# A change to a kernel

A Trainium2 kernel in raw Bass for eight cores. Each change is traced through the code before it is run; then its result is given, and at the end why.

## The inputs

The reference program's inputs, by name, type and shape, before any split over the cores:

~~~text
L0_attn_x: float32 [2, 8192, 1024]
L0_attn_Wq: float32 [1024, 1024]
L0_attn_bq: float32 [1024]
L0_attn_Wk: float32 [1024, 1024]
L0_attn_bk: float32 [1024]
L0_attn_We: float32 [16, 200, 20]
L0_attn_Wr: float32 [16, 200, 20]
L0_attn_Wc: float32 [40, 64]
L0_attn_bc: float32 [64]
L0_attn_Wo: float32 [1024, 1024]
L0_attn_bo: float32 [1024]
L0_ffn_w_gate: float32 [2816, 1024]
L0_ffn_w_up: float32 [2816, 1024]
L0_ffn_w_down: float32 [1024, 2816]
L1_attn_Wi: float32 [1024, 1024]
L1_attn_Wf: float32 [1024, 1024]
L1_attn_Wg: float32 [1024, 1024]
L1_attn_conv_i: float32 [1024, 4]
L1_attn_conv_f: float32 [1024, 4]
L1_attn_g_norm_weight: float32 [1024]
L1_attn_Wo: float32 [1024, 1024]
L1_ffn_We: float32 [8, 1024, 1024]
L1_ffn_be: float32 [8, 1024]
L1_ffn_Wg: float32 [1024, 8]
L1_ffn_bg: float32 [8]
~~~

## The kernel

This version passes the check below. Parts that the changes do not touch are left out, as marked.

~~~python
import numpy as np
import concourse.bass as bass
import concourse.mybir as mybir
from concourse.alu_op_type import AluOpType
from concourse.bass_utils import run_bass_kernel_spmd
F32 = mybir.dt.float32
BF16 = mybir.dt.bfloat16
F16 = mybir.dt.float16
I32 = mybir.dt.int32
AF = mybir.ActivationFunctionType
AX = mybir.AxisListType
ALU = AluOpType
D = 1024
KC = D // 128
H = 16
DKH = 64
LOWR = 20
LEN = 200
LEN2 = LEN - 128
IFF = 2816
ICH = IFF // 128
NEXP = 8
WARM = 128
SIXTH = float(np.float32(1.0 / 6.0) * np.float32(1.0 + 2.0 ** -22))
# ... lines 25 to 36 left out
def build_program(T_MAIN):
    TP = WARM + T_MAIN
    NT = TP // 128
    NTM = T_MAIN // 128
    GRA = _split(TP, 512)
    GRM = _split(T_MAIN, 512)
    NSL = _split(IFF, 512)
    nc = bass.Bass("TRN2", target_bir_lowering=False)
    pin = {}
    def din(name, shape):
        pin[name] = nc.dram_tensor(name, list(shape), F32, kind="ExternalInput").ap()
    din("xin", (TP, D)); din("xg", (LEN, D)); din("mwarm", (128, 1))
# ... lines 49 to 53 left out
    din("Wifg", (KC * 128, 3 * D)); din("Wo1", (128, KC * D))
    din("conv_i", (128, KC * 4)); din("conv_f", (128, KC * 4))
    din("gnw", (128, KC))
    din("WeE", (NEXP * 128, KC * D)); din("beE", (128, D))
    din("WgE", (128, KC * NEXP)); din("bgE", (1, NEXP))
    yout = nc.dram_tensor("y", [T_MAIN, D], F32, kind="ExternalOutput").ap()
    s_scr = nc.dram_tensor("s_scr", [TP, D], F32, kind="Internal").ap()
    wd_scr = nc.dram_tensor("wd_scr", [128, ICH * D], BF16, kind="Internal").ap()
# ... lines 62 to 67 stand in the diff
    def alloc(group, name, shape, dtype=F32):
        g = nc.sbuf_tensor(name, list(shape), dtype)
        groups.setdefault(group, []).append(g)
        return g.__enter__()
    def free_group(group):
        for g in reversed(groups.pop(group)):
            g.__exit__(None, None, None)
    sems = {}
    def sm(name):
        if name not in sems:
            sems[name] = nc.semaphore(name).__enter__()
        return sems[name]
    def wt(e, name, v):
        if v > 0:
            e.wait_ge(sm(name), v)
    pp = [nc.psum_tensor("pp%d" % i, [128, 512], F32).__enter__() for i in range(8)]
# ... lines 84 to 95 left out
    wg1_sb = alloc("AB", "wg1_sb", (128, KC * NEXP), BF16)
    R = 3
# ... lines 98 to 120 left out
    free_group("W1")
# ... lines 122 to 125 left out
    free_group("A2")
    free_group("A")
    HR = 3
# ... lines 129 to 134 left out
    xst = alloc("B", "xst", (128, D), BF16)
    xr = [alloc("B", "xr%d" % i, (128, D)) for i in range(2)]
    free_group("B")
    free_group("AB")
    NB = 2 * NTM + NEXP - 1
# ... lines 140 to 146 left out
    xn1T = alloc("D", "xn1T", (128, KC * TP), BF16)
    wim = [alloc("D", "wim%d" % i, (128, D), BF16) for i in range(3)]
# ... lines 149 to 151 left out
    be8 = alloc("D", "be8", (NEXP, D), BF16)
    ohb = alloc("D", "ohb", (NEXP, NB), BF16)
    tok_i = alloc("D", "tok_i", (128, NB), I32)
    alp_s = alloc("D", "alp_s", (128, NB))
    exp_i = alloc("D", "exp_i", (1, NB), I32)
# ... lines 157 to 161 left out
    rmsv = alloc("D", "rmsv", (128, NTM))
    yb = [xbuf2[:, 512 * i:512 * (i + 1)] for i in range(3)]
    xsT = xbuf2[:, 1536:2048].bitcast(BF16)
# ... lines 165 to 170 stand in the diff
    rev8 = alloc("E1", "rev8", (128, NEXP))
    thr = alloc("E1", "thr", (128, NTM))
    io_r = alloc("E1", "io_r", (128, 128))
    io_b = alloc("E1", "io_b", (128, NB))
# ... lines 175 to 199 left out
    ge7 = alloc("E1", "ge7", (128, NB * (NEXP - 1)))
    ex_f = alloc("E1", "ex_f", (128, NB))
    al12 = alloc("E1", "al12", (128, NC))
    al_h = alloc("E1", "al_h", (128, NC), BF16)
    al_l = alloc("E1", "al_l", (128, NC), BF16)
    a_all = alloc("E1", "a_all", (128, NC * 128), BF16)
    b_eq = alloc("E1", "b_eq", (128, NC * NB), BF16)
    b_all = alloc("E1", "b_all", (128, NC * 4 * NB), BF16)
# ... lines 208 to 214 stand in the diff
        p = PARTS.index((g, w))
        if EM0 <= m < EM0 + EMN and p > 0:
            return 13 * (m - EM0) + p - 1
        return None
    def by_dram(k):
        return k // 5 < EM0 + EMN
    def og_count(k, par):
        return sum(1 for j in range(par, k + 1, 3) if j % 5 > 0 and by_dram(j))
    HB = [(0, 1024), (1024, 1024), (2048, 768)]
    NPRE = 8
    GP = 2
# ... lines 226 to 228 left out
    units += [("X", 0, 0), ("X", 1, 0)]
    for t in range(NT):
        units.append(("H", t, 0))
        if t + 2 < NT:
            units.append(("X", t + 2, 0))
        units += [("H", t, 1), ("H", t, 2)]
    NU = len(units)
    at = {u: i for i, u in enumerate(units)}
    def width(i):
        kind, a, b = units[min(i, NU - 1)]
        return HB[b][1] if kind in ("H", "V") else D
# ... lines 240 to 248 left out
    def blocks(ap, c=128):
        return ap.rearrange("p (j c) -> p j c", c=c)
    def seg(j2, c, base, w):
        return blocks(j2[:, :], c)[:, :, base:base + w]
# ... lines 253 to 261 left out
    GRL = [(0, WARM)] + [(WARM + 512 * i, 512) for i in range(T_MAIN // 512)]
    def o_count(k):
        return 4 * (k // 5) + k % 5
    TB = [pp[6][:, :].bitcast(BF16), pp[7][:, :].bitcast(BF16)]
# ... lines 266 to 278 left out
    for t in range(NT):
# ... lines 280 to 286 left out
        if t + 2 < NT:
            jobs.append(("u", at[("X", t + 2, 0)]))
# ... lines 289 to 291 left out
    jn = {j: n for n, j in enumerate(jobs)}
# ... lines 293 to 297 left out
    def sp_program(e):
        e.dma_start(out=xbuf2[0:128, 0:D], in_=pin["xg"][0:128, :]).then_inc(sm("xg_ld"), 16)
        e.dma_start(out=xbuf2[0:LEN2, D:2 * D], in_=pin["xg"][128:LEN, :]).then_inc(sm("xg_ld"), 16)
        def unit_load(i):
            if i >= NU:
                return
            kind, a, b = units[i]
            if kind not in ("W", "V"):
                return
            if kind == "W":
                src = pin[("wg_nat", "wu_nat")[a]][128 * b:128 * (b + 1), :]
            else:
                src = pin["wd_nat"][128 * a:128 * (a + 1), HB[b][0]:HB[b][0] + HB[b][1]]
            wt(e, "u_round", i - R + 1)
            e.dma_start(out=ubuf[i % R][:, 0:width(i)], in_=src).then_inc(sm("w_ld%d" % (i % R)), 16)
        def v_store(i):
# ... lines 314 to 317 left out
            e.wait_ge(sm("tj_out"), jn[("u", i)] + 1)
            e.dma_start(out=blocks(wd_scr[:, :], D)[:, 8 * b:8 * b + n, 128 * a:128 * (a + 1)],
                        in_=blocks(vst[:, 0:128 * n])).then_inc(sm("vst_st"), 16)
        def x_load(n):
            t = n % NT
            e.dma_start(out=XB[n % 2], in_=pin["xin"][128 * t:128 * (t + 1), :]).then_inc(sm("x_ld%d" % (n % 2)), 16)
        for i in range(R):
            unit_load(i)
        e.dma_start(out=mwarm_sb[:], in_=pin["mwarm"][:]).then_inc(sm("mwarm_ld"), 16)
        e.dma_start(out=bc_sb[:], in_=pin["bc"][:]).then_inc(sm("bc_ld"), 16)
# ... lines 328 to 352 left out
        def s_load(t):
            e.dma_start(out=s_b[t % 2][:], in_=s_scr[128 * t:128 * (t + 1), :]).then_inc(sm("s_ld%d" % (t % 2)), 16)
            e.dma_start(out=xr[t % 2][:], in_=pin["xin"][128 * t:128 * (t + 1), :]).then_inc(sm("xr_ld%d" % (t % 2)), 16)
# ... lines 356 to 358 left out
        def xn1_store(t):
            e.wait_ge(sm("tj_out"), jn[("x1", t)] + 1)
            e.dma_start(out=blocks(xn1_scr[:, :], TP)[:, :, 128 * t:128 * (t + 1)],
                        in_=blocks(xst[:, :])).then_inc(sm("xn1_st"), 16)
# ... lines 363 to 369 left out
        for t in range(NT):
# ... lines 371 to 373 left out
            if t >= 4:
                xn1_store(t - 4)
            if t >= 3:
                xn1_rows(t - 3)
                e.wait_ge(sm("x1_st%d" % ((t - 3) % 2)), 16 * ((t - 3) // 2 + 1))
# ... lines 379 to 385 stand in the diff
        e.dma_start(out=gnw_sb[:], in_=pin["gnw"][:]).then_inc(sm("conv_ld"), 16)
        def xn1T_load(g):
            go, gn = GRL[g]
# ... lines 389 to 411 stand in the diff
            m, o = k // 5, T_MAIN * (k // 5) + GRL[k % 5][0] - WARM
            e.wait_ge(sm("o_full"), o_count(k))
            e.dma_start(out=oT_scr[:, o:o + 512], in_=slg[k % 3][:]).then_inc(sm("og_st%d" % (k % 3)), 16)
# ... lines 415 to 419 left out
        for m in range(EM0 + EMN):
            for g, w in PARTS:
                if w == 0:
                    og_store(5 * m + g - 2)
                b = block_after(m, g, w)
# ... lines 425 to 438 stand in the diff
            e.dma_start(out=XB[T % 2], in_=x1_scr[WARM + 128 * T:WARM + 128 * (T + 1), :]).then_inc(
                sm("xd_ld%d" % (T % 2)), 16)
            if T >= 2:
# ... lines 442 to 448 left out
    def act_program(e):
        def unit_cut(i):
            e.wait_ge(sm("u_norm"), i + 1)
            if i >= R:
                e.wait_ge(sm("tj_mm"), jn[("u", i - R)] + 1)
# ... lines 454 to 462 left out
        def x_norm(t):
            e.wait_ge(sm("ln0_b"), t + 1)
            if t > 0:
                e.wait_ge(sm("tj_mm"), jn[("xn", t - 1)] + 1)
            e.activation(out=xnbf[:], in_=XB[t % 2], func=AF.Identity, bias=ln_ab[:, 2 * t + 1:2 * t + 2],
                         scale=ln_ab[:, 2 * t:2 * t + 1]).then_inc(sm("xnbf_full"), 1)
        def out(job):
            n = jn[job]
            what, i = job
            src, w = TB[bank(n)], D
            e.wait_ge(sm("tj_mm"), n + 1)
# ... lines 474 to 477 left out
            if what == "xn":
                dst = blocks(xnT[i % 2][:, :])
            elif what == "q" or what == "k":
# ... lines 481 to 490 stand in the diff
                if kind == "W":
                    dst = seg((wgT, wuT)[a], IFF, 128 * b, 128)
                elif kind == "V":
                    v = v_no(i)
                    wt(e, "vst_st", 16 * v)
                    dst = blocks(vst[:, 0:w])
                elif kind == "X":
                    wt(e, "gu_mm", 6 * (a - 1))
                    dst = blocks(xqT[a % 2][:, :])
                else:
                    wt(e, "d_mm", 2 * (a - HR + 1))
                    dst = blocks(hqT[a % HR][:, HB[b][0]:HB[b][0] + w])
            e.activation(out=dst, in_=blocks(src[:, 0:w]), func=AF.Copy).then_inc(sm("tj_out"), 1)
        def q_square(t):
            for n in range(2):
                e.wait_ge(sm("q_mm"), 2 * t + n + 1)
                wt(e, "q_ss", t)
                e.activation(out=sq_t[:, 512 * n:512 * (n + 1)], in_=pp[n][:], func=AF.Square).then_inc(sm("q_sq"), 1)
        def k_square(t):
            for n in range(2):
                e.wait_ge(sm("k_mm"), 2 * t + n + 1)
                wt(e, "k_ss", t)
# ... lines 513 to 522 left out
        def s_out(t, n):
            e.wait_ge(sm("s_mm"), 2 * t + n + 1)
            wt(e, "s_st", 16 * t)
# ... lines 526 to 536 left out
        for half, blk in enumerate((ablk, bblk)):
            e.wait_ge(sm("fill"), 3)
            e.wait_ge(sm("ab_mm"), half + 1)
            for par in range(2):
                e.activation(out=blocks(blk[64 * par:64 * (par + 1), :])[:, :, 64 * par:64 * (par + 1)],
                             in_=blocks(pp[4 + half][64 * par:64 * (par + 1), :], DKH),
# ... lines 543 to 551 left out
        def head_root(t):
            e.wait_ge(sm("q_ss"), t + 1)
            e.wait_ge(sm("k_ss"), t + 1)
            wt(e, "kn_full", t)
# ... lines 556 to 591 left out
        def h_silu(t, s):
# ... lines 593 to 597 left out
            e.wait_ge(sm("gu_mm"), 6 * t + s + 1)
            e.activation(out=ubuf[i % R][:, c:c + n], in_=pp[2 * (s % GP)][:, 0:n], func=AF.Silu).then_inc(sm("h_silu"), 1)
        def unit_src(i):
            kind, a, b = units[i]
# ... lines 602 to 616 left out
        def ln1_norm(t):
            e.wait_ge(sm("ln1_b"), t + 1)
            if t > 0:
                e.wait_ge(sm("tj_mm"), jn[("x1", t - 1)] + 1)
# ... lines 621 to 692 left out
        def part_out(m, g, w):
# ... lines 694 to 703 left out
            e.wait_ge(sm(nm + "_mm"), k + 1)
# ... lines 705 to 722 left out
        def gates(k):
            gn = GRL[k % 5][1]
            e.wait_ge(sm("conv_i"), 3 * (k + 1))
            e.activation(out=ci[k % 3][:, 0:gn], in_=ci[k % 3][:, 0:gn], func=AF.Silu).then_inc(sm("i_silu"), 1)
            e.wait_ge(sm("conv_f"), 3 * (k + 1))
            e.activation(out=cf[k % 2][:, 0:gn], in_=cf[k % 2][:, 0:gn], func=AF.Sigmoid).then_inc(sm("f_sig"), 1)
# ... lines 729 to 734 left out
        def xs_out(b):
# ... lines 736 to 739 left out
            e.activation(out=xsT, in_=TB[1], func=AF.Copy).then_inc(sm("xsT_full"), 1)
# ... lines 741 to 772 left out
    def dve_program(e):
# ... lines 774 to 784 left out
        def inc(ins):
            ins.then_inc(sm("q_step"), 1)
            step[0] += 1
# ... lines 788 to 796 left out
        def ln_finish(p, slot, nm, i):
# ... lines 798 to 801 left out
            e.tensor_scalar(out=b, in0=mv[0:p, 0:1], scalar1=a, scalar2=-1.0, op0=ALU.mult,
                            op1=ALU.mult).then_inc(sm(nm + "_b"), 1)
            return a, b
        def unit_ready(i):
            kind, t, j = units[i]
# ... lines 807 to 811 left out
            else:
                for s in (2 * j, 2 * j + 1):
# ... lines 814 to 816 left out
                    e.tensor_tensor(out=part, in0=part, in1=pp[2 * (s % GP) + 1][:, 0:n],
                                    op=ALU.mult).then_inc(sm("h_mul"), 1)
                e.wait_ge(sm("h_mul"), 6 * t + 2 * j + 2)
            wt(e, "u_full", i - R + 1)
        def unit_step(i, norm=True, rounding=True):
            F, r = width(i), i % R
# ... lines 823 to 845 left out
            if norm:
                e.wait_ge(sm("q_step"), n0)
                e.tensor_tensor(out=blocks(ubuf[r][:, 0:F], 16), in0=blocks(ubuf[r][:, 0:F], 16),
                                in1=each16(uam[i % 2], nb), op=ALU.mult).then_inc(sm("u_norm"), 1)
# ... lines 850 to 854 left out
        for i, p in ((0, 128), (1, LEN2)):
# ... lines 856 to 860 left out
            e.tensor_scalar(out=(qn_bf, kn_bf)[i][0:p, :], in0=x, scalar1=a, scalar2=b,
                            op0=ALU.mult, op1=ALU.add).then_inc(sm("xng_full"), 1)
# ... lines 863 to 871 left out
        for t in range(NT):
# ... lines 873 to 887 left out
            for c, (nm, dst) in enumerate((("q", qn_bf), ("k", kn_bf))):
                if t > 0:
                    e.wait_ge(sm("tj_mm"), jn[(nm, t - 1)] + 1)
                for n in range(2):
                    ins = e.tensor_tensor(out=blocks(dst[:, 512 * n:512 * (n + 1)], DKH),
# ... lines 893 to 895 left out
                ins.then_inc(sm(nm + "n_full"), 1)
# ... lines 897 to 905 left out
        for i in range(NWA, NU):
            unit_step(i)
            kind, t, j = units[i]
# ... lines 909 to 921 left out
        def conv(m, g):
            k, (go, gn) = 5 * m + g, GRL[g]
            for tap in range(3):
                for raw, cb, csb, nm in ((rawi, ci, conv_i_sb, "i"), (rawf, cf, conv_f_sb, "f")):
# ... lines 926 to 934 left out
                    e.scalar_tensor_tensor(out=cb[k % ring][:, 0:gn], in0=raw[k % 2][:, tap:tap + gn],
                                           scalar=csb[:, 4 * m + tap:4 * m + tap + 1], in1=cb[k % ring][:, 0:gn],
                                           op0=ALU.mult, op1=ALU.add).then_inc(sm("conv_" + nm), 1)
# ... lines 938 to 940 left out
        def gate_scan(k):
            gn = GRL[k % 5][1]
            e.wait_ge(sm("i_silu"), k + 1)
            e.wait_ge(sm("f_sig"), k + 1)
            e.scalar_tensor_tensor(out=ci[k % 3][:, 0:gn], in0=cf[k % 2][:, 0:gn], scalar=-1.0,
                                   in1=ci[k % 3][:, 0:gn], op0=ALU.add, op1=ALU.mult).then_inc(sm("gate"), 1)
# ... lines 947 to 952 left out
            e.tensor_tensor_scan(out=ci[k % 3][:, 0:gn], data0=cf[k % 2][:, 0:gn], data1=ci[k % 3][:, 0:gn],
                                 initial=init, op0=ALU.mult, op1=ALU.add).then_inc(sm("scan"), 1)
            e.wait_ge(sm("scan"), k + 1)
            e.tensor_copy(out=hc[:, k % 2:k % 2 + 1], in_=ci[k % 3][:, gn - 1:gn]).then_inc(sm("hc"), 1)
        def gated(k):
# ... lines 958 to 961 left out
            if by_dram(k):
                dst = slg[k % 3][:]
            else:
                e.wait_ge(sm("e_mm"), 2 * NB)
                dst = oT[:, T_MAIN * m + o:T_MAIN * m + o + 512]
            e.scalar_tensor_tensor(out=dst, in0=ci[k % 3][:], scalar=ngnw[:, m:m + 1], in1=slg[k % 3][:],
                                   op0=ALU.mult, op1=ALU.mult).then_inc(sm("o_full"), 1)
# ... lines 969 to 979 left out
        inc(e.tensor_reduce(out=zm1[:], in_=zb(z_sb[:, :]), axis=AX.X, op=ALU.max))
        chk()
        for zs, zm, oh in ((z_sb, zm1, oh1), (z2, zm2, oh2)):
            inc(e.tensor_tensor(out=zb(w8[:, :]), in0=zb(zs[:, :]), in1=over(zm), op=ALU.is_ge))
            chk()
            inc(e.tensor_tensor(out=zb(w8[:, :]), in0=zb(w8[:, :]), in1=each_t(rev8), op=ALU.mult))
            chk()
            inc(e.tensor_reduce(out=first[:], in_=zb(w8[:, :]), axis=AX.X, op=ALU.max))
# ... lines 988 to 990 left out
            if oh is oh1:
                inc(e.scalar_tensor_tensor(out=z2[:], in0=oh1[:], scalar=-1e30, in1=z_sb[:], op0=ALU.mult,
                                           op1=ALU.add))
                chk()
                inc(e.tensor_reduce(out=zm2[:], in_=zb(z2[:, :]), axis=AX.X, op=ALU.max))
# ... lines 996 to 999 left out
        inc(e.tensor_tensor_scan(out=cum[:], data0=rmask[:], data1=pp[4][:, 128:256], initial=0.0, op0=ALU.mult,
                                 op1=ALU.add))
        chk()
        inc(e.tensor_tensor(out=more[:].rearrange("p (c t) -> p c t", t=NTM),
                            in0=cum[:].rearrange("p (c t) -> p c t", t=NTM)[:, :, NTM - 1:NTM].broadcast_to(
                                [128, NEXP, NTM]),
                            in1=thr[:, :].unsqueeze(1).broadcast_to([128, NEXP, NTM]), op=ALU.is_gt))
        inc(e.tensor_tensor(out=slot[:], in0=cum[:], in1=pp[4][:, 128:256], op=ALU.subtract))
        chk()
        inc(e.tensor_reduce(out=pc[:], in_=more[:].rearrange("p (c t) -> p c t", t=NTM), axis=AX.X, op=ALU.add))
        inc(e.tensor_tensor(out=slot[:], in0=slot[:], in1=pp[4][:, 0:128], op=ALU.add))
        chk()
        inc(e.tensor_tensor_scan(out=cinc[:], data0=one8[:], data1=pc[:], initial=0.0, op0=ALU.mult, op1=ALU.add))
        chk()
        inc(e.tensor_tensor(out=base[:], in0=cinc[:], in1=pc[:], op=ALU.subtract))
        inc(e.tensor_tensor(out=ge7[:].rearrange("p (b c) -> p b c", c=NEXP - 1),
                            in0=io_b[:, :].unsqueeze(2).broadcast_to([128, NB, NEXP - 1]),
                            in1=cinc[:, 0:NEXP - 1].unsqueeze(1).broadcast_to([128, NB, NEXP - 1]), op=ALU.is_ge))
        chk()
        inc(e.scalar_tensor_tensor(out=slot[:].rearrange("p (c t) -> p c t", t=NTM),
                                   in0=base[:, :].unsqueeze(2).broadcast_to([128, NEXP, NTM]), scalar=128.0,
# ... lines 1021 to 1027 stand in the diff
            inc(e.tensor_tensor(out=zb(w8[:, :]), in0=zb(oh[:, :]), in1=ze(slot[:, :]), op=ALU.mult))
            chk()
            inc(e.tensor_reduce(out=posf[:, NTM * c:NTM * (c + 1)], in_=zb(w8[:, :]), axis=AX.X, op=ALU.add))
            chk()
        inc(e.tensor_copy(out=pos_i[:], in_=posf[:]))
        chk()
        inc(e.tensor_scalar(out=blk_i[:], in0=pos_i[:], scalar1=7, scalar2=None, op0=ALU.logical_shift_right))
        inc(e.tensor_scalar(out=row_i[:], in0=pos_i[:], scalar1=127, scalar2=None, op0=ALU.bitwise_and))
        chk()
        inc(e.tensor_copy(out=blk_f[:], in_=blk_i[:]))
        inc(e.tensor_copy(out=row_f[:], in_=row_i[:]))
        e.wait_ge(sm("z_exp"), 1)
        inc(e.tensor_scalar(out=zm1[:], in0=zm2[:], scalar1=1.0, scalar2=None, op0=ALU.add))
        chk()
        inc(e.reciprocal(out=al12[:, 0:NTM], in_=zm1[:]))
        chk()
        inc(e.tensor_tensor(out=al12[:, NTM:NC], in0=al12[:, 0:NTM], in1=zm2[:], op=ALU.mult))
        chk()
        inc(e.tensor_copy(out=al_h[:], in_=al12[:]))
        chk()
        inc(e.tensor_tensor(out=al_l[:], in0=al12[:], in1=al_h[:], op=ALU.subtract))
        inc(e.tensor_tensor(out=blocks(a_all[:, :]), in0=io_r[:, :].unsqueeze(1).broadcast_to([128, NC, 128]),
                            in1=row_f[:, :].unsqueeze(2).broadcast_to([128, NC, 128]), op=ALU.is_equal))
        inc(e.tensor_tensor(out=blocks(b_eq[:, :], NB), in0=io_b[:, :].unsqueeze(1).broadcast_to([128, NC, NB]),
                            in1=blk_f[:, :].unsqueeze(2).broadcast_to([128, NC, NB]), op=ALU.is_equal))
        chk()
        b4 = blocks(b_all[:, :], 4 * NB)
        inc(e.tensor_scalar(out=b4[:, :, 0:NB], in0=blocks(b_eq[:, :], NB), scalar1=io_p[:, 0:1], scalar2=None,
                            op0=ALU.mult))
        for i, col in enumerate((io_t, al_h)):
            inc(e.tensor_tensor(out=b4[:, :, NB * (i + 1):NB * (i + 2)], in0=blocks(b_eq[:, :], NB),
                                in1=col[:, :].unsqueeze(2).broadcast_to([128, NC, NB]), op=ALU.mult))
        chk()
        e.tensor_tensor(out=b4[:, :, 3 * NB:4 * NB], in0=blocks(b_eq[:, :], NB),
                        in1=al_l[:, :].unsqueeze(2).broadcast_to([128, NC, NB]),
                        op=ALU.mult).then_inc(sm("rt_in"), 1)
        e.wait_ge(sm("conv_ld"), 48)
        inc(e.tensor_scalar(out=ngnw[:], in0=gnw_sb[:], scalar1=-1.0, scalar2=None, op0=ALU.mult))
        def row_tables():
            e.wait_ge(sm("rt_mm"), 2)
            inc(e.tensor_copy(out=tok4[:], in_=pp[5][:, 0:4 * NB]))
            chk()
            inc(e.scalar_tensor_tensor(out=tok4[:, 0:NB], in0=tok4[:, NB:2 * NB], scalar=128.0, in1=tok4[:, 0:NB],
                                       op0=ALU.mult, op1=ALU.add))
            chk()
            inc(e.tensor_scalar(out=tok_i[:], in0=tok4[:, 0:NB], scalar1=float(WARM), scalar2=None, op0=ALU.add))
            chk()
            e.tensor_tensor(out=alp_s[:], in0=tok4[:, 2 * NB:3 * NB], in1=tok4[:, 3 * NB:4 * NB],
                            op=ALU.add).then_inc(sm("rt_done"), 1)
# ... lines 1077 to 1086 left out
        e.tensor_scalar(out=rmsv[:], in0=pp[3][:, 0:NTM], scalar1=1.0 / D, scalar2=1e-5, op0=ALU.mult,
# ... lines 1088 to 1091 left out
        for T in range(NTM):
            e.wait_ge(sm("g1_full"), T + 1)
            for n in range(2):
                dst = acc[:, D * T + 512 * n:D * T + 512 * (n + 1)]
                e.wait_ge(sm("s1_mm"), 2 * T + n + 1)
                e.scalar_tensor_tensor(out=dst, in0=pp[4 + 2 * (T % 2) + n][:], scalar=rmsv[:, T:T + 1], in1=dst,
                                       op0=ALU.mult, op1=ALU.mult).then_inc(sm("y_mul"), 1)
    def pool_program(e):
# ... lines 1100 to 1103 left out
        for nm, row, col, w in (("bq", 0, 0, D), ("bk", 32, 0, D), ("bo", 64, 0, D), ("bgE", 0, D, NEXP)):
            e.dma_start(out=bias3[row:row + 1, col:col + w], in_=pin[nm][:]).then_inc(sm("bias_ld"), 16)
        for half, (dst, nm) in enumerate(((wel_sb, "WeL"), (wrl_sb, "WrL"))):
            e.dma_start(out=dst[0:128, 0:H * LOWR], in_=pin[nm][0:128, :]).then_inc(sm("wel_ld"), 16)
            e.dma_start(out=dst[0:LEN2, H * LOWR:2 * H * LOWR], in_=pin[nm][128:LEN, :]).then_inc(sm("wel_ld"), 16)
            e.dma_start(out=wc_sb[:, DKH * half:DKH * (half + 1)],
                        in_=pin["Wc"][LOWR * half:LOWR * (half + 1), :]).then_inc(sm("wel_ld"), 16)
        for dst, nm in ((wq_sb, "Wq"), (wk_sb, "Wk"), (wo_sb, "Wo0")):
            e.dma_start(out=dst[:], in_=pin[nm][:]).then_inc(sm(nm + "_ld"), 16)
        e.dma_start(out=wg1_sb[:], in_=pin["WgE"][:]).then_inc(sm("wg1_ld"), 16)
        def unit_scale(i):
            r, nb = i % R, width(i) // 16
            e.wait_ge(sm("u_round"), i + 1)
            out = blocks(ubig[r][:, 0:width(i)], 16)
            e.tensor_tensor(out=out, in0=out, in1=each16(usc[r], nb), op=ALU.mult).then_inc(sm("u_full"), 1)
        def x1_out(t):
            sb = s_b[t % 2]
            e.wait_ge(sm("g_full"), 2 * (t + 1))
            e.wait_ge(sm("s_ld%d" % (t % 2)), 16 * (t // 2 + 1))
            e.tensor_tensor(out=sb[:], in0=sb[:], in1=g_t[:], op=ALU.mult).then_inc(sm("x1_mul"), 1)
            e.wait_ge(sm("x1_mul"), t + 1)
            e.wait_ge(sm("xr_ld%d" % (t % 2)), 16 * (t // 2 + 1))
            e.tensor_tensor(out=sb[:], in0=sb[:], in1=xr[t % 2][:], op=ALU.add).then_inc(sm("x1_full"), 1)
# ... lines 1127 to 1150 stand in the diff
               allow_small_or_imprecise_dtypes=True).then_inc(sm("rt_const"), 1)
        e.iota(thr[:], [[128, NTM]], base=0, channel_multiplier=0,
               allow_small_or_imprecise_dtypes=True).then_inc(sm("rt_const"), 1)
        e.iota(io_r[:], [[1, 128]], base=0, channel_multiplier=0,
               allow_small_or_imprecise_dtypes=True).then_inc(sm("rt_const"), 1)
        e.iota(io_b[:], [[1, NB]], base=0, channel_multiplier=0,
# ... lines 1157 to 1163 left out
        e.memset(tri[:], 1.0).then_inc(sm("rt_one"), 1)
        e.memset(ones2[:], 1.0).then_inc(sm("rt_one"), 1)
        e.wait_ge(sm("rt_one"), 3)
# ... lines 1167 to 1181 stand in the diff
            wt(e, "xs_tr", b - 1)
# ... lines 1183 to 1198 stand in the diff
        def pair(T, c):
            if T >= NTM:
                return
# ... lines 1202 to 1206 left out
            e.indirect_dma_start(acc[:, D * T:D * (T + 1)], None, y_scr[:, :],
                                 bass.IndirectOffsetOnAxis(ap=pos_i[:, NTM * c + T:NTM * c + T + 1], axis=0),
                                 compute_op=(ALU.add if c == 1 else ALU.bypass)).then_inc(
                                     sm("y%d_ld%d" % (c + 1, T % 4)), 16)
        for T in range(4):
# ... lines 1212 to 1219 stand in the diff
        for T in range(NTM):
            at_ = acc[:, D * T:D * (T + 1)]
            e.wait_ge(sm("y_mul"), 2 * (T + 1))
            e.wait_ge(sm("xd_ld%d" % (T % 2)), 16 * (T // 2 + 1))
            e.tensor_tensor(out=at_, in0=at_, in1=XB[T % 2], op=ALU.add).then_inc(sm("y_full"), 1)
    def pe_program(e):
        def tr(job):
            n = jn[job]
            what, i = job
            b, w = bank(n), D
            wt(e, "tj_out", n - 1)
# ... lines 1231 to 1239 left out
            elif what == "z":
                e.wait_ge(sm("tj_out"), jn[("x1", i)] + 1)
                if i == 1:
                    e.wait_ge(sm("wg1_ld"), 16)
# ... lines 1244 to 1250 stand in the diff
            else:
                e.wait_ge(sm("u_full"), i + 1)
                src, w = ubig[i % R], width(i)
            for c in range(w // 128):
                ins = e.transpose(TB[b][:, 128 * c:128 * (c + 1)], src[:, 128 * c:128 * (c + 1)], ident[:])
            ins.then_inc(sm("tj_mm"), 1)
# ... lines 1257 to 1260 left out
        for half, src in enumerate((wel_sb, wrl_sb)):
            for h in range(H):
# ... lines 1263 to 1265 left out
                ins = e.matmul(out, src[0:LEN2, LOWR * (H + h):LOWR * (H + h + 1)],
                               kn_bf[0:LEN2, DKH * h:DKH * (h + 1)], start=False, stop=True)
                if h % 8 == 7:
                    ins.then_inc(sm("we_mm"), 1)
        for half in range(2):
            e.wait_ge(sm("wet_full"), 2 * half + 2)
            for h in range(H):
                par = h % 2
                ins = e.matmul(pp[4 + half][64 * par:64 * (par + 1), DKH * (h // 2):DKH * (h // 2 + 1)],
# ... lines 1275 to 1277 left out
            ins.then_inc(sm("ab_mm"), 1)
        def proj(out, bias, lhs, w, n, done):
            e.matmul(out[:], sel[:, 128 * bias:128 * (bias + 1)], bias3[:, 512 * n:512 * (n + 1)],
                     start=True, stop=False)
            for k in range(KC):
                ins = e.matmul(out[:], lhs[:, 128 * k:128 * (k + 1)], w[:, D * k + 512 * n:D * k + 512 * (n + 1)],
                               start=False, stop=(k == KC - 1))
            ins.then_inc(sm(done), 1)
        def qk(t):
            e.wait_ge(sm("tj_out"), jn[("xn", t)] + 1)
# ... lines 1288 to 1291 left out
            wt(e, "qn_full", t)
# ... lines 1293 to 1296 left out
            wt(e, "kn_full", t)
            for n in range(2):
                proj(pp[2 + n], 1, xnT[t % 2], wk_sb, n, "k_mm")
        def m(t, half):
            if half == 0:
                e.wait_ge(sm("tj_out"), jn[("k", t)] + 1)
            if t == 0:
                e.wait_ge(sm("ab_full"), 4)
            wt(e, "mT_full", 2 * t + half)
            for j in range(4):
# ... lines 1307 to 1310 left out
                ins = e.matmul(out, bblk[:, 128 * jj:128 * (jj + 1)], knT[t % 2][:, 128 * jj:128 * (jj + 1)],
                               start=False, stop=True)
            ins.then_inc(sm("m_mm"), 1)
        def s_proj(t, n):
# ... lines 1315 to 1317 left out
            wt(e, "s_full", 2 * t + n)
# ... lines 1319 to 1343 left out
        def gate_up(t, s):
# ... lines 1345 to 1349 left out
            if s == 0:
                e.wait_ge(sm("tj_out"), jn[("u", at[("X", t, 0)])] + 1)
            wt(e, "h_mul", g - 1)
            for k in range(KC):
# ... lines 1354 to 1356 left out
                ins = e.matmul(pp[2 * (s % GP) + 1][:, 0:n], lhs, wuT[:, IFF * k + o:IFF * k + o + n],
                               start=(k == 0), stop=(k == KC - 1))
            ins.then_inc(sm("gu_mm"), 1)
        def down(t, half):
# ... lines 1361 to 1363 left out
            if half == 0:
                e.wait_ge(sm("tj_out"), jn[("u", at[("H", t, 2)])] + 1)
                wt(e, "g_full", 2 * t)
            for k in range(11 * half, 11 * half + 11):
                for n in range(2):
                    ins = e.matmul(pp[4 + n][:], hqT[t % HR][:, 128 * k:128 * (k + 1)],
                                   wdT[:, D * k + 512 * n:D * k + 512 * (n + 1)],
                                   start=(k == 0), stop=(k == ICH - 1))
            ins.then_inc(sm("d_mm"), 1)
        def u_tr(kind, t, j):
            tr(("u", at[(kind, t, j)]))
        tr(("u", NWA - 2))
        tr(("u", NWA - 1))
        u_tr("X", 0, 0)
        for t in range(NT):
# ... lines 1379 to 1384 left out
            if t == 0:
                u_tr("X", 1, 0)
# ... lines 1387 to 1399 left out
            if t + 2 < NT:
                u_tr("X", t + 2, 0)
# ... lines 1402 to 1412 left out
        for t in (NT - 2, NT - 1):
            tr(("x1", t))
            tr(("z", t))
# ... lines 1416 to 1424 stand in the diff
            else:
# ... lines 1426 to 1432 stand in the diff
            if k % 5 == 0:
                return
            m, g = k // 5, k % 5
# ... lines 1436 to 1439 left out
            for i in range(4):
                T = 4 * (g - 1) + i
                ins = e.matmul(pp[3][:, T:T + 1], sqb[k % 2][:, 128 * i:128 * (i + 1)], onesb[:],
                               start=False, stop=(k == 5 * KC - 1 and i == 3))
            ins.then_inc(sm("rms_mm"), 1)
        def xs_tr(b):
            if b == NB:
                return
            e.wait_ge(sm("xs_ld%d" % (b % 2)), 16 * (b // 2 + 1))
            wt(e, "xsT_full", b)
            for c in range(KC):
                ins = e.transpose(TB[1][:, 128 * c:128 * (c + 1)], xs[b % 2][:, 128 * c:128 * (c + 1)], ident[:])
# ... lines 1452 to 1461 stand in the diff
                    wt(e, "y_ev", u - 2)
# ... lines 1463 to 1475 stand in the diff
                e.wait_ge(sm("rt_done"), 1)
                xs_tr(0)
            for g, w in PARTS:
# ... lines 1479 to 1490 left out
                if k == 1 and w == 2:
                    e.wait_ge(sm("rt_in"), 2)
                    for i in range(NC):
                        ins = e.matmul(pp[5][:, 0:4 * NB], a_all[:, 128 * i:128 * (i + 1)],
                                       b_all[:, 4 * NB * i:4 * NB * (i + 1)], start=(i == 0), stop=(i == NC - 1))
                    ins.then_inc(sm("rt_mm"), 1)
# ... lines 1497 to 1501 left out
        e.wait_ge(sm("oT_ld"), 16)
        e.wait_ge(sm("o_full"), 4 * KC)
        for T in range(NTM):
            for n in range(2):
                if T < 2:
                    e.wait_ge(sm("y_ev"), 2 * NB)
                else:
                    e.wait_ge(sm("y_mul"), 2 * (T - 2) + n + 1)
                for c in range(KC):
                    ins = e.matmul(pp[4 + 2 * (T % 2) + n][:],
                                   oT[:, T_MAIN * c + 128 * T:T_MAIN * c + 128 * (T + 1)],
                                   wo1[:, D * c + 512 * n:D * c + 512 * (n + 1)],
                                   start=(c == 0), stop=(c == KC - 1))
                ins.then_inc(sm("s1_mm"), 1)
# ... lines 1516 to 1522 left out
def _host_stage(inputs, T_MAIN, L):
    x = np.asarray(inputs["L0_attn_x"], dtype=np.float32)
    B = x.shape[0]
# ... lines 1526 to 1535 left out
    shared = {
# ... lines 1537 to 1542 left out
        "Wifg": np.ascontiguousarray(np.concatenate(
            [cols(f32["L1_attn_W" + c]) for c in "ifg"], axis=2).reshape(KC * 128, 3 * D)),
# ... lines 1545 to 1547 left out
        "WeE": np.concatenate([rows(w) for w in f32["L1_ffn_We"]], axis=0),
        "beE": np.tile(f32["L1_ffn_be"], (128 // NEXP, 1)),
# ... lines 1550 to 1568 left out
def kernel(**inputs):
    T_MAIN, L = 2048, 8192
# ... lines 1571 to 1576 left out
~~~

## The check

Each version is built for the chip and then run in the instruction-level simulator with its race detector on. The run must end, and the outputs must be finite and agree with the reference within bounds. A version can fail by a data race, a semaphore race, a deadlock, NaN or inf, wrong values, a read of memory that it has not written, or a refusal by the build. The simulator fills memory that was never written with NaN and refuses most reads of bytes that still belong to an earlier tile.

## Change 1, to the kernel above

~~~diff
--- before.py
+++ after.py
@@ -62,6 +62,8 @@
     xn1_scr = nc.dram_tensor("xn1_scr", [128, KC * TP], BF16, kind="Internal").ap()
     xn1r_scr = nc.dram_tensor("xn1r_scr", [TP, D], BF16, kind="Internal").ap()
     y_scr = nc.dram_tensor("y_scr", [(2 * NTM + NEXP - 1) * 128, D], F32, kind="Internal").ap()
+    wim_scr = nc.dram_tensor("wim_scr", [KC * 128, 3 * D], BF16, kind="Internal").ap()
+    weE_scr = nc.dram_tensor("weE_scr", [NEXP * 128, KC * D], BF16, kind="Internal").ap()
     oT_scr = nc.dram_tensor("oT_scr", [128, 6 * T_MAIN], BF16, kind="Internal").ap()
     x1_scr = nc.dram_tensor("x1_scr", [TP, D], F32, kind="Internal").ap()
     groups = {}
@@ -165,6 +167,7 @@
     oT = alloc("F", "oT", (128, KC * T_MAIN), BF16)
     acc = alloc("F", "acc", (128, NTM * D))
     wo1 = alloc("F", "wo1", (128, KC * D), BF16)
+    wimF = [alloc("F", "wimF%d" % i, (128, D), BF16) for i in range(3)]
     free_group("F")
     epad = alloc("E1", "epad", (128, 6 * KC * D), BF16)
     NC = 2 * NTM
@@ -208,7 +211,7 @@
     tok4 = alloc("E1", "tok4", (128, 4 * NB))
     free_group("E1")
     weE8_at = (nc.sbuf_base + 31) // 32 * 32
-    weE8 = alloc("D", "weE8", (128, NEXP * KC * D), BF16)
+    weE8 = [alloc("D", "weE8_%d" % c, (128, NEXP * D), BF16) for c in range(KC)]
     EM0, EMN = 3, 3
     PARTS = [(g, w) for g in range(5) for w in range(3 if g > 0 else 2)]
     def block_after(m, g, w):
@@ -379,7 +382,6 @@
                 s_load(t - 1)
             if t >= 2:
                 x1_store(t - 2)
-        xn1_store(NT - 4)
         e.wait_ge(sm("gu_mm"), 6 * NT)
         e.dma_start(out=conv_i_sb[:], in_=pin["conv_i"][:]).then_inc(sm("conv_ld"), 16)
         e.dma_start(out=conv_f_sb[:], in_=pin["conv_f"][:]).then_inc(sm("conv_ld"), 16)
@@ -389,23 +391,30 @@
             e.wait_ge(sm("xn1_st"), 16 * ((go + gn) // 128))
             e.dma_start(out=blocks(xn1T[:, :], TP)[:, :, go:go + gn],
                         in_=blocks(xn1_scr[:, :], TP)[:, :, go:go + gn]).then_inc(sm("xn1T_ld%d" % g), 16)
-        for g in range(4):
-            xn1T_load(g)
+        def wim_load(m, w):
+            nm = "ifg"[w]
+            wt(e, nm + "_mm", (5 if w < 2 else 4) * m)
+            e.dma_start(out=wim[w][:], in_=wim_scr[128 * m:128 * (m + 1), D * w:D * (w + 1)]).then_inc(
+                sm("wim_ld_" + nm), 16)
+        xn1T_load(0)
+        e.wait_ge(sm("wimc_st"), 16 * KC)
+        for w in range(3):
+            wim_load(0, w)
+        xn1T_load(1)
         xn1_rows(NT - 3)
-        xn1_store(NT - 3)
         e.wait_ge(sm("x1_st%d" % ((NT - 3) % 2)), 16 * ((NT - 3) // 2 + 1))
         s_load(NT - 1)
+        xn1T_load(2)
+        xn1T_load(3)
         for t in (NT - 2, NT - 1):
             x1_store(t)
             xn1_rows(t)
-            xn1_store(t)
-        e.wait_ge(sm("xn1_st"), 16 * NT)
+        e.wait_ge(sm("xn1_st"), 16 * (NT - 4))
         e.wait_ge(sm("xn1r_st"), 16 * NT)
         e.wait_ge(sm("mwarm_ld"), 16)
         e.wait_ge(sm("x1_st0"), 16 * ((NT + 1) // 2))
         e.wait_ge(sm("x1_st1"), 16 * (NT // 2))
         meet(e, 1)
-        xn1T_load(4)
         def og_store(k):
             if k < 0 or k % 5 == 0 or not by_dram(k):
                 return
@@ -425,14 +434,22 @@
                 if b is not None:
                     y_half(2 * b)
                     y_half(2 * b + 1)
+                if g == 4:
+                    wim_load(m + 1, w)
         for k in (5 * (EM0 + EMN) - 2, 5 * (EM0 + EMN) - 1):
             og_store(k)
         for i in range(3):
             e.wait_ge(sm("og_st%d" % i), 16 * og_count(5 * KC - 1, i))
             e.wait_ge(sm("y_wr%d" % i), 16 * ((2 * NB - i + 2) // 3))
         e.wait_ge(sm("e_mm"), 2 * NB)
+        for w in range(3):
+            e.dma_start(out=wimF[w][:], in_=wim_scr[128 * (KC - 1):128 * KC, D * w:D * (w + 1)]).then_inc(
+                sm("wimF_ld"), 16)
         w = T_MAIN * (EM0 + EMN)
-        e.dma_start(out=oT[:, 0:w], in_=oT_scr[:, :]).then_inc(sm("oT_ld"), 16)
+        e.dma_start(out=oT[:, 0:w], in_=oT_scr[:, 0:w]).then_inc(sm("oT_ld"), 16)
+        for m in range(EM0 + EMN, KC - 2):
+            for w in range(3):
+                wim_load(m + 1, w)
         for T in range(NTM):
             if T >= 2:
                 e.wait_ge(sm("y_full"), T - 1)
@@ -481,10 +498,14 @@
                 wt(e, "m_mm", 2 * (i - 1))
                 dst = blocks((qnT if what == "q" else knT)[i % 2][:, :])
             elif what == "x1":
-                wt(e, "xn1_st", 16 * i)
-                if i >= 2:
-                    e.wait_ge(sm("tj_mm"), jn[("z", i - 1)] + 1)
-                dst = blocks(xst[:, :])
+                if i + 4 >= NT:
+                    e.wait_ge(sm("gu_mm"), 6 * NT)
+                    dst = blocks(xn1T[:, :], TP)[:, :, 128 * i:128 * (i + 1)]
+                else:
+                    wt(e, "xn1_st", 16 * i)
+                    if i >= 2:
+                        e.wait_ge(sm("tj_mm"), jn[("z", i - 1)] + 1)
+                    dst = blocks(xst[:, :])
             else:
                 kind, a, b = units[i]
                 w = width(i)
@@ -1021,7 +1042,7 @@
                                    in1=slot[:].rearrange("p (c t) -> p c t", t=NTM), op0=ALU.mult, op1=ALU.add))
         inc(e.tensor_reduce(out=ex_f[:], in_=ge7[:].rearrange("p (b c) -> p b c", c=NEXP - 1), axis=AX.X, op=ALU.add))
         chk()
-        inc(e.tensor_scalar(out=exp_i[:], in0=ex_f[0:1, :], scalar1=float(KC * D), scalar2=None, op0=ALU.mult))
+        inc(e.tensor_scalar(out=exp_i[:], in0=ex_f[0:1, :], scalar1=float(D), scalar2=None, op0=ALU.mult))
         inc(e.tensor_scalar(out=ohb[:], in0=ex_f[0:NEXP, :], scalar1=io_p[0:NEXP, 0:1], scalar2=None,
                             op0=ALU.is_equal))
         for c, oh in enumerate((oh1, oh2)):
@@ -1127,24 +1148,17 @@
         for i in range(NU):
             kind, a, b = units[i]
             unit_scale(i)
+            if kind == "X" and 2 <= a < 2 + KC:
+                m = a - 2
+                e.dma_start(out=wim_scr[128 * m:128 * (m + 1), :],
+                            in_=pin["Wifg"][128 * m:128 * (m + 1), :]).then_inc(sm("wimc_st"), 16)
             if (kind == "X" and a >= 4) or (kind == "H" and b == 0 and a + 2 >= NT):
                 x1_out(a - 4 if kind == "X" else a - 2)
-        def wim_load(m, w):
-            nm = "ifg"[w]
-            if m > 0:
-                e.wait_ge(sm(nm + "_mm"), (5 if w < 2 else 4) * m)
-            e.dma_start(out=wim[w][:], in_=pin["Wifg"][128 * m:128 * (m + 1), D * w:D * (w + 1)]).then_inc(
-                sm("wim_ld_" + nm), 16)
-        def we_load(i):
-            e.dma_start(out=weE8[:, KC * D * i:KC * D * (i + 1)],
-                        in_=pin["WeE"][128 * i:128 * (i + 1), :]).then_inc(sm("weE_ld"), 16)
-        e.wait_ge(sm("gu_mm"), 6 * NT)
-        for w in range(3):
-            wim_load(0, w)
-        e.dma_start(out=be8[:], in_=pin["beE"][0:NEXP, :]).then_inc(sm("weE_ld"), 16)
+        def we_load(c):
+            e.dma_start(out=blocks(weE8[c][:, :], D),
+                        in_=pin["WeE"][:, D * c:D * (c + 1)].rearrange("(x p) n -> p x n", p=128)).then_inc(
+                            sm("weE_ld"), 16)
         x1_out(NT - 2)
-        we_load(0)
-        we_load(1)
         x1_out(NT - 1)
         meet(e, 1)
         e.iota(rev8[:], [[-1, NEXP]], base=NEXP, channel_multiplier=0,
@@ -1167,15 +1181,12 @@
         e.memset(rmask[:].rearrange("p (c t) -> p c t", t=NTM)[:, :, 0:1], 0.0).then_inc(sm("rt_const"), 1)
         e.affine_select(out=tri[:], in_=tri[:], pattern=[[1, 128]], compare_op=ALU.is_gt, fill=0.0, base=0,
                         channel_multiplier=-1).then_inc(sm("rt_const"), 1)
-        WE = [(2, 3, 4), (5,), (6, 7), ()]
-        for m in range(EM0 + 1):
-            if m > 0:
-                for w in range(3):
-                    wim_load(m, w)
-            if m == EM0 - 1:
-                e.wait_ge(sm("rt_done"), 1)
-            for i in WE[m]:
-                we_load(i)
+        e.dma_start(out=be8[:], in_=pin["beE"][0:NEXP, :]).then_inc(sm("be_ld"), 16)
+        for c in range(6):
+            we_load(c)
+        e.wait_ge(sm("rt_done"), 1)
+        for c in range(6, KC):
+            we_load(c)
         def gather(b):
             if b >= NB:
                 return
@@ -1183,16 +1194,8 @@
             e.indirect_dma_start(xs[b % 2][:], None, xn1r_scr[:, :],
                                  bass.IndirectOffsetOnAxis(ap=tok_i[:, b:b + 1], axis=0)).then_inc(
                                      sm("xs_ld%d" % (b % 2)), 16)
-        gather(0)
-        gather(1)
-        for m in range(EM0, EM0 + EMN):
-            for i in range(2, 13):
-                gather(13 * (m - EM0) + i)
-            wim_load(m + 1, 0)
-            wim_load(m + 1, 1)
-            gather(13 * (m - EM0 + 1))
-            gather(13 * (m - EM0 + 1) + 1)
-            wim_load(m + 1, 2)
+        for b in range(NB):
+            gather(b)
         e.wait_ge(sm("e_mm"), 2 * NB)
         for i in range(3):
             e.wait_ge(sm("y_wr%d" % i), 16 * ((2 * NB - i + 2) // 3))
@@ -1212,8 +1215,6 @@
             pair(T, 0)
         for T in range(NTM):
             if T == 6:
-                for w in range(3):
-                    wim_load(KC - 1, w)
                 e.dma_start(out=wo1[:], in_=pin["Wo1"][:]).then_inc(sm("wo1_ld"), 16)
             pair(T, 1)
             pair(T + 4, 0)
@@ -1244,7 +1245,8 @@
                 zo = pp[6 + b][:, 0:NEXP]
                 e.matmul(zo, sel[0:1, 0:128], bias3[0:1, D:D + NEXP], start=True, stop=False)
                 for c in range(KC):
-                    ins = e.matmul(zo, xst[:, 128 * c:128 * (c + 1)], wg1_sb[:, NEXP * c:NEXP * (c + 1)], start=False,
+                    x = xst[:, 128 * c:128 * (c + 1)] if i + 4 < NT else xn1T[:, TP * c + 128 * i:TP * c + 128 * (i + 1)]
+                    ins = e.matmul(zo, x, wg1_sb[:, NEXP * c:NEXP * (c + 1)], start=False,
                                    stop=(c == KC - 1))
                 ins.then_inc(sm("tj_mm"), 1)
                 return
@@ -1416,9 +1418,13 @@
         meet(e, 1)
         def l1_part(m, g, w):
             k, (go, gn), nm = 5 * m + g, GRL[g], "ifg"[w]
+            wm = wim[w] if m + 1 < KC else wimF[w]
             if g == 0 or (w == 2 and g == 1):
-                e.wait_ge(sm("wim_ld_" + nm), 16 * (m + 1))
-            if m == 0 and w == 0:
+                if m + 1 < KC:
+                    e.wait_ge(sm("wim_ld_" + nm), 16 * (m + 1))
+                else:
+                    e.wait_ge(sm("wimF_ld"), 16 * 3)
+            if m == 0 and w == 0 and g < 4:
                 e.wait_ge(sm("xn1T_ld%d" % g), 16)
             if w == 2:
                 wt(e, "slg_full", 4 * m + g - 1)
@@ -1426,7 +1432,7 @@
                 wt(e, nm + "_raw", k)
                 wt(e, nm + "_head", 4 * m + g)
             for c in range(KC):
-                ins = e.matmul(pp[w][:, 0:gn], wim[w][:, 128 * c:128 * (c + 1)],
+                ins = e.matmul(pp[w][:, 0:gn], wm[:, 128 * c:128 * (c + 1)],
                                xn1T[:, TP * c + go:TP * c + go + gn], start=(c == 0), stop=(c == KC - 1))
             ins.then_inc(sm(nm + "_mm"), 1)
         def rms_mm(k):
@@ -1452,10 +1458,11 @@
             ins.then_inc(sm("xs_tr"), 1)
         def expert_block(b):
             if b == 0:
-                e.wait_ge(sm("weE_ld"), 16 * (NEXP + 1))
+                e.wait_ge(sm("weE_ld"), 16 * KC)
+                e.wait_ge(sm("be_ld"), 16)
             with e.register() as reg:
                 e.reg_load(reg, exp_i[0:1, b:b + 1])
-                x = e.snap(reg, min_val=0, max_val=(NEXP - 1) * KC * D)
+                x = e.snap(reg, min_val=0, max_val=(NEXP - 1) * D)
                 e.wait_ge(sm("xsT_full"), b + 1)
                 for n in range(2):
                     u = 2 * b + n
@@ -1463,13 +1470,15 @@
                     out = pp[4 + u % 3][:]
                     e.matmul(out, ohb[:, b:b + 1].broadcast_to([NEXP, 128]), be8[:, 512 * n:512 * (n + 1)],
                              start=True, stop=False)
+                    o = x + 512 * n
                     for c in range(KC):
-                        o = x + (D * c + 512 * n)
-                        ins = e.matmul(out, xsT[:, 128 * c:128 * (c + 1)], weE8[:, bass.ds(o, 512)],
+                        ins = e.matmul(out, xsT[:, 128 * c:128 * (c + 1)], weE8[c][:, bass.ds(o, 512)],
                                        start=False, stop=(c == KC - 1))
-                        for v in ((o,) if c + n > 0 else ()) + (o * 2, o * 2 + weE8_at):
-                            e.free_register(e.to_reg(v))
+                        e.free_register(e.to_reg(o * 2 + (weE8_at + 2 * NEXP * D * c)))
                     ins.then_inc(sm("e_mm"), 1)
+                    e.free_register(e.to_reg(o * 2))
+                    if n == 1:
+                        e.free_register(e.to_reg(o))
                 e.free_register(e.to_reg(x))
         for m in range(KC):
             if m == EM0:
~~~

### Trace

1. Hunks in order.
 - Two DRAM scratches, `wim_scr` and `weE_scr`; nothing printed uses `weE_scr`.
 - `wimF`, three (128, 1024) BF16 tiles, ends group F.
 - `weE8` becomes eight tiles split by chunk `c`.
 - SP loses `xn1_store(13..16)` and `xn1T_load(4)`, and gains `wim_load` and the `wimF` loads.
 - ACT writes x1 jobs 13..16 straight into `xn1T`.
 - `exp_i` scales by `D`.
 - Pool casts `Wifg` into `wim_scr` (`wimc_st`), loads `weE8` by chunk after the meet, and runs all gathers in one loop.
 - PE reads `xn1T` for late z jobs, `wimF` for m = 7, and new register offsets.

2. Sizes: T_MAIN = 2048, TP = 2176, NT = 17, NTM = 16, NB = 39. F is `oT` 32768 + `acc` 65536 + `wo1` 16384 + `wimF` 6144 = 120832 bytes per partition. The eight `weE8` tiles total 131072, as the single one did. F stays below that, so the printed overlay does not raise the peak.

3. Does the cast finish before its reads? `if kind == "X" and 2 <= a < 2 + KC` covers a = 2..9: eight DMAs, 128 increments. SP waits `16 * KC` = 128 before its first `wim_scr` read, so only the full total passes. The source is F32 and the destination BF16; the Trainium skill ties a casting DMA to GpSimd, which issues it. The SP loads are BF16 to BF16. This closes.

4. `wim` ring. For m = 0, `wt(..., 0)` waits for nothing, but SP has passed `gu_mm >= 102`, as Pool had before. For m = 0..5 the g == 4 branch loads m+1 after `i_mm` or `f_mm` reaches 5(m+1), or `g_mm` 4(m+1). All readers of chunk m have then finished. PE waits `16 * (m + 1)` before chunk m, so one load per semaphore is in flight. At m = 5 chunk 6 is loaded, and `range(6, 6)` adds none. m = 7 uses `wimF`, with `wimF_ld` 48 from three DMAs.

5. Can SP stall against PE here? At (4,0), p = 11, so `block_after` gives 13(m−3)+10. SP handles that block's y halves, then waits `i_mm` 5(m+1), incremented by part (4,0) itself. The loads for w = 1, 2 follow their own parts. PE needs chunk m+1 only at the next m. Blocks handled before each load belong to the same part or earlier ones, so the printed waits form no cycle.

6. `wimF` against `weE8`: offset 114688..120832 lies in `weE8[7]` if F and `weE8` share a base, as the free order indicates. SP writes it after `e_mm >= 2 * NB`, when the last expert matmul has finished. `wo1` ends at 114688, so the two do not overlap.

7. `weE8` loads against E1. `epad` is 6·8·1024·2 = 98304 bytes, exactly six 16384-byte tiles. `for c in range(6)` therefore touches only `epad` after the meet, and c = 6, 7 wait `rt_done`. `alp_s`, last in `row_tables`, increments it after the `tok4` reads. PE waits `weE_ld` 128 and `be_ld` 16: eight loads plus one.

8. Index: the load puts WeE row 128x+p, column D·c+n, at `weE8[c][p, D*x+n]`. `exp_i` is x·D, and `o = x + 512 * n` reaches at most 7168+512, plus 512 = 8192, the tile width. The old index KC·D·x + D·c + 512n named the same weights. `weE8_at + 2 * NEXP * D * c` steps 16384 bytes, a multiple of 32, so consecutive tiles match it.

9. Register frees: for n = 0, `o` equals `x`, which is freed after the loop. For n = 1, `o` is freed once. `o * 2` is freed once per n, and the base sum once per c. Each use precedes its free.

10. Gathers: `tok_i` is written before `rt_done`, on which Pool has already waited, and the ring keeps `wt(e, "xs_tr", b - 1)`. The old grouping served only the interleaved `wim` loads, which have left Pool.

11. `xn1T` groups: GRL is (0,128), (128,512), (640,512), (1152,512), (1664,512). Groups 0..3 are tiles 0..12 and their waits are 16, 80, 144 and 208. Stores 0..12 remain, the last being `xn1_store(t - 4)` at t = 16; 208 is reachable, and the meet also waits 208. Group 4 is tiles 13..16, exactly `i + 4 >= NT`.

12. Who orders ACT's write of group 4 before PE's read? Each z job waits `tj_out >= jn[("x1", i)] + 1` for its tile, and PE performs z up to i = 16 before the layer-1 parts. Dropping the load wait for `g < 4` is therefore covered. The new z index `TP * c + 128 * i` agrees with the written blocks. SP's loads write other columns. Jobs 13..16 no longer touch `xst`, so they do not need its store wait.

13. Can `e.wait_ge(sm("gu_mm"), 6 * NT)` in `out(("x1", 13))` block ACT before an activation that gate_up(16,5) needs? gate_up(16,5), g = 101, waits `h_mul` 100, hence silu (16,3). If PE ran z 13, or ACT ran x1 13, before those, the engines would lock.

14. The placement lines are left out in the job list, ACT and PE. Printed evidence is partial. X(t+2)'s output already waits `gu_mm` 6(t+1), so a wait on the current iteration's gates works at that point. SP at t takes `xn1_store(t - 4)` beside `xn1_rows(t - 3)`, consistent with job 13 falling after iteration 16. Pool runs `x1_out(13)` right after H(15,0), so iteration 15 is not excluded. This question stays open; no printed line shows a cycle.

15. Could group 4 of `xn1T` overwrite a live buffer? Groups 0..3 of the same interleaved chunks were already loaded after `gu_mm` 102 while the tail ran, and ACT makes the same wait. Only a buffer hidden in 1024-byte gaps could differ, and those allocations are left out.

16. Removed Pool waits: `gu_mm` was needed for `wim`, `be8` and the first two `weE8` loads. SP now makes it for `wim`, and `be8` and those loads move after the meet. The old `wim_load(7)` before `wo1` protected `wim`; `wo1` still follows `e_mm >= 2 * NB`.

17. The counts, offsets and overlays printed all agree. The riskiest new access is ACT's direct write of `xn1T` for tiles 13..16. Its data are closed by the z wait on `tj_out` and its overlay by `gu_mm` 6·NT. The remaining danger is the unseen position of job 13, which would mean a deadlock. A pass is the forecast.

Verdict before the run: it passes the check (chance of passing: 66 in 100).

### Result

The version passed the check.

## Why change 1 passed

A near version read memory that it had not written, or went out of bounds:

~~~text
RuntimeError: Attempt to read data for sbuf tensor weEc0 (id: 149) accessed memory that's potentially conflicting with
  - weE8 (line 73, 
~~~

From that version to this one:

~~~diff
--- before.py
+++ after.py
@@ -211,8 +211,6 @@
     tok4 = alloc("E1", "tok4", (128, 4 * NB))
     free_group("E1")
-    weEc = [alloc("E2", "weEc%d" % c, (128, NEXP * D), BF16) for c in range(KC)]
-    free_group("E2")
     weE8_at = (nc.sbuf_base + 31) // 32 * 32
-    weE8 = alloc("D", "weE8", (128, NEXP * KC * D), BF16)
+    weE8 = [alloc("D", "weE8_%d" % c, (128, NEXP * D), BF16) for c in range(KC)]
     EM0, EMN = 3, 3
     PARTS = [(g, w) for g in range(5) for w in range(3 if g > 0 else 2)]
@@ -1157,13 +1155,10 @@
             if (kind == "X" and a >= 4) or (kind == "H" and b == 0 and a + 2 >= NT):
                 x1_out(a - 4 if kind == "X" else a - 2)
-        def we_load(i, c0, c1):
-            e.dma_start(out=weE8[:, :].rearrange("p (c e n) -> p c e n", e=NEXP, n=D)[:, c0:c1, i, :],
-                        in_=blocks(pin["WeE"][128 * i:128 * (i + 1), D * c0:D * c1], D)).then_inc(sm("weE_ld"), 16)
+        def we_load(c):
+            e.dma_start(out=blocks(weE8[c][:, :], D),
+                        in_=pin["WeE"][:, D * c:D * (c + 1)].rearrange("(x p) n -> p x n", p=128)).then_inc(
+                            sm("weE_ld"), 16)
         x1_out(NT - 2)
         x1_out(NT - 1)
-        e.wait_ge(sm("gu_mm"), 6 * NT)
-        e.dma_start(out=be8[:], in_=pin["beE"][0:NEXP, :]).then_inc(sm("weE_ld"), 16)
-        we_load(0, 0, 6)
-        we_load(1, 0, 6)
         meet(e, 1)
         e.iota(rev8[:], [[-1, NEXP]], base=NEXP, channel_multiplier=0,
@@ -1187,9 +1182,10 @@
         e.affine_select(out=tri[:], in_=tri[:], pattern=[[1, 128]], compare_op=ALU.is_gt, fill=0.0, base=0,
                         channel_multiplier=-1).then_inc(sm("rt_const"), 1)
-        for i in range(2, NEXP):
-            we_load(i, 0, 6)
+        e.dma_start(out=be8[:], in_=pin["beE"][0:NEXP, :]).then_inc(sm("be_ld"), 16)
+        for c in range(6):
+            we_load(c)
         e.wait_ge(sm("rt_done"), 1)
-        for i in range(NEXP):
-            we_load(i, 6, KC)
+        for c in range(6, KC):
+            we_load(c)
         def gather(b):
             if b >= NB:
@@ -1463,5 +1459,6 @@
         def expert_block(b):
             if b == 0:
-                e.wait_ge(sm("weE_ld"), 16 * (2 * NEXP + 1))
+                e.wait_ge(sm("weE_ld"), 16 * KC)
+                e.wait_ge(sm("be_ld"), 16)
             with e.register() as reg:
                 e.reg_load(reg, exp_i[0:1, b:b + 1])
@@ -1476,5 +1473,5 @@
                     o = x + 512 * n
                     for c in range(KC):
-                        ins = e.matmul(out, xsT[:, 128 * c:128 * (c + 1)], weEc[c][:, bass.ds(o, 512)],
+                        ins = e.matmul(out, xsT[:, 128 * c:128 * (c + 1)], weE8[c][:, bass.ds(o, 512)],
                                        start=False, stop=(c == KC - 1))
                         e.free_register(e.to_reg(o * 2 + (weE8_at + 2 * NEXP * D * c)))
~~~

The version could most easily have broken at the expert weights, where the load, the read and the freed register address must all name the same bytes. The near version wrote `weE8` as one large tile but read it through a second set of names, `weEc[c][:, bass.ds(o, 512)]`, allocated in group E2, freed, and then overlaid by `weE8`. Its message reports that read: reading `weEc0` touched memory "potentially conflicting with" `weE8`. The rule follows from the message and the diff: in the simulator, for most reads, bytes must be read through the tile that currently owns them, and a shared address is not enough.

The passing version keeps one owner: `weE8 = [alloc("D", "weE8_%d" % c, ...)]`, written by `out=blocks(weE8[c][:, :], D)` and read by `weE8[c][:, bass.ds(o, 512)]`. Row 128x+p of `WeE`, columns D·c onward, lands at column D·x of tile c. `exp_i` holds x·1024, so `o + 512` ends at most at 8192, the tile width. Each tile is 16384 bytes, so `weE8_at + 2 * NEXP * D * c` steps from one to the next. PE waits for all eight loads, `16 * KC` = 128, and for `be_ld` 16.

The trace in hindsight. The forecast was right. Steps 7 and 8 decided it: they match each load, index and wait on `weE8[c]`, though the trace named another access, the direct `xn1T` write, as riskiest.

One sentence of step 12 is false: "Dropping the load wait for `g < 4`". The line `if m == 0 and w == 0 and g < 4:` keeps the wait for groups 0..3 and drops it for group 4. The step's argument is about group 4, so its conclusion holds.

Steps 6 and 15 rested on left-out allocations, and steps 13 and 14 on the left-out job order. The pass settles the possible deadlock at job 13 and the `xn1T` overlay for the simulator only; chip not run.

To carry over. When a tile is split or renamed over reused memory, check that its writer and its reader use the tile that now owns the bytes, and that the index scale and full load count follow the new layout.
